# A change to a kernel

A Trainium2 kernel in raw Bass. Each change is traced through the code before it is run; then its result is given, and at the end why.

## The inputs

The reference program's inputs, by name, type and shape:

~~~text
x: float32 [64, 128, 128]
ctx_1024: float32 [64, 77, 128]
L0_attn_W_dq: float32 [128, 32]
L0_attn_W_uq: float32 [32, 128]
L0_attn_W_dkv: float32 [128, 32]
L0_attn_W_uk: float32 [32, 128]
L0_attn_W_uv: float32 [32, 128]
L0_attn_W_o: float32 [128, 128]
L0_xattn_ln_gamma: float32 [128]
L0_xattn_ln_beta: float32 [128]
L0_xattn_w_q: float32 [128, 1024]
L0_xattn_w_kv: float32 [128, 2048]
L0_xattn_w_out: float32 [1024, 128]
L0_xattn_b_out: float32 [128]
L0_xattn_gate: float32 [1]
L0_ffn_Wg: float32 [8, 128]
L0_ffn_W1: float32 [8, 352, 128]
L0_ffn_W2: float32 [8, 352, 128]
L0_ffn_W3: float32 [8, 128, 352]
L1_attn_Wq: float32 [128, 128]
L1_attn_Wk: float32 [128, 128]
L1_attn_Wv: float32 [128, 128]
L1_attn_Wo: float32 [128, 128]
L1_attn_bo: float32 [128]
L1_xattn_Wq: float32 [128, 128]
L1_xattn_bq: float32 [128]
L1_xattn_Wk: float32 [128, 128]
L1_xattn_bk: float32 [128]
L1_xattn_Wv: float32 [128, 128]
L1_xattn_bv: float32 [128]
L1_xattn_Wo: float32 [128, 128]
L1_xattn_bo: float32 [128]
L1_xattn_w1: float32 [64, 3]
L1_xattn_b1: float32 [64]
L1_xattn_w2: float32 [64, 64]
L1_xattn_b2: float32 [64]
L1_xattn_w3: float32 [1, 64]
L1_xattn_b3: float32 [1]
L1_ffn_router_w: float32 [128, 4]
L1_ffn_router_b: float32 [4]
L1_ffn_load_balancer: float32 [4]
L1_ffn_sw_w1: float32 [128, 512]
L1_ffn_sw_w3: float32 [128, 512]
L1_ffn_sw_w2: float32 [512, 128]
L1_ffn_me_eq_w: float32 [128, 128]
L1_ffn_me_eq_b: float32 [128]
L1_ffn_me_wv: float32 [128, 128]
L1_ffn_me_bv: float32 [128]
L1_ffn_me_wo: float32 [128, 128]
L1_ffn_me_bo: float32 [128]
L1_ffn_me_c1w: float32 [128, 256]
L1_ffn_me_c1b: float32 [256]
L1_ffn_me_c2w: float32 [256, 128]
L1_ffn_me_c2b: float32 [128]
L1_ffn_ce_syn_w: float32 [128, 128]
L1_ffn_ce_syn_b: float32 [128]
L1_ffn_ce_wv: float32 [128, 128]
L1_ffn_ce_bv: float32 [128]
L1_ffn_ce_wo: float32 [128, 128]
L1_ffn_ce_bo: float32 [128]
L1_ffn_ce_n1g: float32 [128]
L1_ffn_ce_n1b: float32 [128]
L1_ffn_ce_f1w: float32 [128, 256]
L1_ffn_ce_f1b: float32 [256]
L1_ffn_ce_f2w: float32 [256, 128]
L1_ffn_ce_f2b: float32 [128]
L1_ffn_ce_n2g: float32 [128]
L1_ffn_ce_n2b: float32 [128]
L1_ffn_ce_gen_w: float32 [128, 128]
L1_ffn_ce_gen_b: float32 [128]
L1_ffn_ml_w1: float32 [128, 512]
L1_ffn_ml_b1: float32 [512]
L1_ffn_ml_w2: float32 [512, 128]
L1_ffn_ml_b2: float32 [128]
~~~

## The kernel

This version passes the check below. Parts that the changes do not touch are left out, as marked.

~~~python
from contextlib import ExitStack
import numpy as np
import concourse.bass as bass
import concourse.mybir as mybir
F32 = mybir.dt.float32
F32R = mybir.dt.float32r
BF16 = mybir.dt.bfloat16
I32 = mybir.dt.int32
ALU = mybir.AluOpType
ACT = mybir.ActivationFunctionType
AX = mybir.AxisListType
P = 128
D = 128
HEADS = 16
HD = 8
GROUPS = 4
GROUP = 4
STRIP = 32
HALF = 64
EPS = 1e-5
MASKED = -1e30
UNROLL = 4
EXPERTS = 8
# ... lines 24 to 26 left out
class Slot:
    def __init__(self, t, odd, steps, fixed, ring):
        self.t, self.odd, self.steps, self.fixed, self.ring = t, odd, steps, fixed, ring
    def step(self, lag):
        if self.fixed and not 0 <= self.t - lag < self.steps:
            return None
        return self.t - lag, (self.odd - lag) % self.ring
# ... lines 34 to 45 left out
def wait(eng, sem, value):
    if not (isinstance(value, int) and value <= 0):
        eng.wait_ge(sem, value)
class Core:
    def __init__(self, nc, inputs, out, batches):
        self.nc, self.inp, self.out, self.B = nc, inputs, out, batches
# ... lines 52 to 116 left out
def scalars_of_four(c, pool, own, done, s, st, second, shift, begun=None):
# ... lines 118 to 124 left out
    half, minus_half, minus_one = (c.powers[:, k, :] for k in range(3))
# ... lines 126 to 137 left out
    nc.gpsimd.tensor_tensor(mean, both, half, ALU.mult)
# ... lines 139 to 178 left out
def self_attention(c, scale):
    nc, B = c.nc, c.B
    ctx, sb, ps, sem = stage_scope(c)
    with ctx:
        xn = sb("xn", [P, 2, D])
        xT = sb("xT", [P, 2, P])
        signed = [sb(f"signed_{n}", [P, GROUPS, P], F32R) for n in "qk"]
        q, k = (sb(n, [P, UNROLL, GROUP, P], F32R) for n in "qk")
        q_shift = sb("q_shift", [P, 2, GROUPS, P], F32R)
# ... lines 188 to 192 left out
        pad = sb("pad", [P, 2, GROUP, GROUPS, STRIP])
        e = sb("e", [P, 2, HEADS, P])
        oz = sb("oz", [P, 512])
# ... lines 196 to 198 left out
        ps_misc, ps_qk, ps_o, ps_z = ps("ps_misc"), ps("ps_qk"), ps("ps_o"), ps("ps_z")
        ps_x, ps_v, ps_oT, ps_y = (ps_misc[:, n * P:n * P + P] for n in range(4))
        ps_s = [ps(f"ps_s{i}") for i in range(GROUPS)]
        made = sem("made")
        names = ("xn_ready", "xT_ps", "xT_ready", "q_ps", "k_ps", "v_ps", "q_signed", "k_signed", "q_ready", "k_ready", "v_ready",
                 "nat_ps", "max_done", "own", "pad_ready", "pad_ps", "shift_ready", "sT_ps", "exp_done", "o_ps", "oz_ready",
                 "z_ps", "rz_ready", "o_ready", "oT_ps", "oT_ready", "y_ps", "x_done")
        (xn_ready, xT_ps, xT_ready, q_ps, k_ps, v_ps, q_signed, k_signed, q_ready, k_ready, v_ready,
         nat_ps, max_done, own, pad_ready, pad_ps, shift_ready, sT_ps, exp_done, o_ps, oz_ready,
         z_ps, rz_ready, o_ready, oT_ps, oT_ready, y_ps, x_done) = (sem(n) for n in names)
        four = sb("four", [P, 10, 4])
        stats_done, scaled, rated = sem("stats_done"), sem("scaled"), sem("rated")
        stats_in, in_scaled, in_rated = sem("stats_in"), sem("in_scaled"), sem("in_rated")
        block = ctx.enter_context(nc.Block())
        AHEAD = 8
        TURN, PROJECT, SCORE, SHIFT, WEIGH, VALUE, LAST, OUT = (AHEAD + n for n in range(1, 9))
        LAG = OUT
        def strip(t):
            return slice(STRIP * t, STRIP * t + STRIP)
        def half(t):
            return slice(HALF * t, HALF * t + HALF)
        def upto(sl, n):
# ... lines 221 to 254 stand in the diff
                    ins = nc.tensor.matmul(ps_qk[:, g * P:g * P + P], w[:, g, :], xT[:, u % 2, :], start=True, stop=True)
# ... lines 256 to 263 stand in the diff
                    wait(pe, v_ready, upto(sl, s + OUT - PROJECT))
                    nc.tensor.matmul(ps_y, oT[:, :], c.w["a0_o"][:, :], start=True, stop=True).then_inc(y_ps, 1)
                if projected:
                    s, u = projected
# ... lines 268 to 273 stand in the diff
                    wait(pe, o_ready, s + SHIFT - VALUE)
                    for g in range(GROUPS):
                        ins = nc.tensor.transpose(ps_z[:, g * P:g * P + P],
                                                  pad[:, u % 2, g, :, :].rearrange("p t r -> p (t r)"), c.ident[:, :])
                    ins.then_inc(pad_ps, 1)
                if at := sl.step(VALUE):
                    s, u = at
                    pe.wait_ge(exp_done, (s + 1) * GROUPS)
                    pe.wait_ge(v_ready, s + 1)
                    wait(pe, oz_ready, s)
                    for n in range(HEADS):
                        j, g = divmod(n, GROUPS)
                        h = GROUP * g + j
# ... lines 287 to 300 stand in the diff
                    wait(pe, xT_ready, upto(sl, s + LAST - TURN + 1))
                    wait(pe, x_done, s)
                    nc.tensor.transpose(ps_oT, o[:, u % 2, :], c.ident[:, :]).then_inc(oT_ps, 1)
                if projected:
# ... lines 305 to 310 stand in the diff
                if at := sl.step(VALUE):
                    s, u = at
                    pe.wait_ge(oz_ready, s + 1)
                    pe.wait_ge(shift_ready, upto(sl, s + VALUE - SHIFT + 1))
                    wait(pe, o_ready, s)
                    for j in range(GROUP):
                        ins = nc.tensor.transpose(ps_z[:, j * P:j * P + P], oz[:, j * P:j * P + P], c.ident[:, :])
                    ins.then_inc(z_ps, 1)
            run_slots(pe, slot, B, LAG)
        def grouped(bank):
            return bank[:, :].rearrange("p (g t) -> p g t", g=GROUPS)
        @block.scalar
        def _(act):
            act.wait_ge(made, 1)
# ... lines 325 to 332 stand in the diff
                                     ACT.Exp, scale=scale).then_inc(exp_done, 1)
            def slot(sl):
                weighed, projected = sl.step(WEIGH), sl.step(PROJECT)
                if projected:
                    s, u = projected
                    act.wait_ge(q_ps, s + 1)
# ... lines 339 to 363 stand in the diff
                    wait(act, k_ready, s)
# ... lines 365 to 378 stand in the diff
                    wait(act, xT_ps, s - 1)
                    nc.scalar.activation(xn[:, u % 2, :], c.x[:, s, :], ACT.Identity, scale=c.rstd[:, bass.ds(s, 1)],
                                         bias=c.shift[:, bass.ds(s, 1)]).then_inc(xn_ready, 1)
            run_slots(act, slot, B, LAG)
        @block.sync
        def _(sp):
            for name, tile in c.later:
                sp.dma_start(tile, c.inp[name]).then_inc(c.rest, 16)
            sp.wait_ge(made, 2)
            each = 17
            for n in range(CLEARS):
                sp.wait_ge(x_done, 2 * n + 1)
                for rows in (c.f0_x, c.f0_y):
                    sp.dma_start(rows.rearrange("(p r) d -> p r d", p=P)[:, n * each:n * each + each, :],
                                 zeros[:, :].unsqueeze(1).broadcast_to([P, each, D])).then_inc(c.cleared, 16)
            sp.wait_ge(c.cleared, 2 * 16 * CLEARS)
        @block.gpsimd
        def _(pool):
            nc.gpsimd.memset(v1[:, :, :, :], 1.0).then_inc(made, 1)
            nc.gpsimd.memset(zeros[:, :], 0.0).then_inc(made, 1)
            for s in range(0, B + 16, 4):
                if s < B:
                    pool.wait_ge(stats_in, s + 4)
                    scalars_of_four(c, pool, in_scaled, in_rated, s, four, False, True)
                if 0 <= (done := s - 16) < B - 4:
                    pool.wait_ge(stats_done, done + 4)
                    scalars_of_four(c, pool, scaled, rated, done, four, True, False)
        @block.vector
        def _(dve):
# ... lines 408 to 418 stand in the diff
            def parts(at, n, out, done, ready):
                s, u = at
                dve.wait_ge(done, s + 1)
                nc.vector.scalar_tensor_tensor(out=out[:, u, :, :], in0=grouped(ps_qk), scalar=c.w["a0_split"][:, 3 * n + 1:3 * n + 2],
# ... lines 423 to 436 stand in the diff
                    nc.vector.tensor_tensor(c.x[:, s, :], c.x[:, s, :], ps_y, ALU.add).then_inc(x_done, 1)
                if projected:
                    wait(dve, shift_ready, projected[0] - 3)
                    parts(projected, 0, q, q_signed, q_ready)
                if at := sl.step(SHIFT):
                    s, u = at
                    dve.wait_ge(pad_ps, s + 1)
# ... lines 444 to 449 stand in the diff
                    wait(dve, pad_ps, s - 1)
                    left = nmax[:, :]
                    for n in range(2):
                        nc.vector.tensor_copy(part[:, n, :], left).then_inc(own, 1)
                        dve.wait_ge(own, 4 * s + 2 * n + 1)
                        nc.vector.tensor_copy(pad[:, u % 2, :, :, 3 * HD + n], strips(part[:, n, :]))
                        nc.vector.tensor_tensor(rest[:, n, :], left, part[:, n, :], ALU.subtract).then_inc(own, 1)
                        left = rest[:, n, :]
                        dve.wait_ge(own, 4 * s + 2 * n + 2)
                    nc.vector.tensor_copy(pad[:, u % 2, :, :, 3 * HD + 2], strips(left)).then_inc(pad_ready, 1)
                if at := sl.step(OUT):
                    s, u = at
                    dve.wait_ge(x_done, s + 1)
                    nc.vector.bn_stats(c.stats[:, s, :], c.x[:, s, :]).then_inc(stats_done, 1)
                if projected:
                    wait(dve, sT_ps, 2 * (projected[0] - 3))
                    parts(projected, 1, k, k_signed, k_ready)
                if at := sl.step(VALUE):
                    s, u = at
                    dve.wait_ge(z_ps, s + 1)
                    z = ps_z[:, :].rearrange("p (j g r) -> p g j r", j=GROUP, g=GROUPS)
# ... lines 471 to 474 left out
                    nc.vector.tensor_tensor(o[:, u % 2, :].rearrange("p (g j d) -> p g j d", g=GROUPS, j=GROUP), z[:, :, :, 0:HD],
                                            heads.unsqueeze(3).broadcast_to([P, GROUPS, GROUP, HD]), ALU.mult).then_inc(o_ready, 1)
            run_slots(dve, slot, B, LAG)
def wide_weights(c):
    nc = c.nc
    ctx, sb, ps, sem = stage_scope(c)
    with ctx:
        bank = [ps(f"bank{n}") for n in range(4)]
        tg = sb("tg", [P, 1])
        ready, gated, a_hi, a_lo, v_hi, done = (sem(n) for n in ("ready", "gated", "a_hi", "a_lo", "v_hi", "done"))
# ... lines 485 to 491 left out
        def _(pe):
            pe.wait_ge(c.rest, c.rest_count)
            for h in range(HEADS):
                ins = nc.tensor.matmul(bank[h // 4][:, (h % 4) * P:(h % 4) * P + P], c.w["x0_k"][:, h, :], c.w["x0_q"][:, h, :],
                                       start=True, stop=True)
                if h % 4 == 3:
                    ins.then_inc(ready, 1)
        @block.scalar
        def _(act):
            act.wait_ge(c.rest, c.rest_count)
            nc.scalar.activation(tg[:, :], c.w["x0_gate"][:, :], ACT.Tanh).then_inc(gated, 1)
            nc.scalar.activation(c.x0_v[0][:, :], c.w["x0_v"][:, :], ACT.Copy).then_inc(v_hi, 1)
            for n in range(4):
                act.wait_ge(ready, n + 1)
                nc.scalar.activation(heads(c.x0_a[0], n), bank[n][:, :].rearrange("p (h d) -> p h d", h=4), ACT.Copy).then_inc(a_hi, 1)
# ... lines 507 to 518 left out
def cross_attention_wide(c):
    nc, B = c.nc, c.B
    K = c.keys
    DH = 64
    PAIRS = HEADS // 2
    BATCHES = 4
    BODY = 2 * BATCHES
    W = 4 * K
    ctx, sb, ps, sem = stage_scope(c)
    with ctx:
        xn, xT = sb("xn", [P, 2, D]), sb("xT", [P, 2, P])
# ... lines 530 to 538 left out
        p = sb("p", [P, 2, GROUPS, GROUP, K])
# ... lines 540 to 543 left out
        st, half, minus = sb("st", [P, 10, BATCHES]), sb("half", [P, BATCHES]), sb("minus", [P, BATCHES])
# ... lines 545 to 547 left out
        mask = sb("mask", [P, 2 * BATCHES - 1, EXPERTS], BF16)
        lead, row = sb("lead", [P, BATCHES]), sb("row", [P, 2, BATCHES])
        ps_s = ps("ps_s", (P, GROUPS, 512))
        ps_misc, ps_o = ps("ps_misc"), ps("ps_o")
        ps_x, ps_y, ps_rT = (ps_misc[:, n * P:n * P + P] for n in range(3))
# ... lines 553 to 555 left out
        names = ("xn_ready", "xT_ps", "xT_ready", "x_hi_ready", "x_lo_ready", "made_one", "raw_ready", "keys_hi_ready", "keys_lo_ready", "u_ps", "u_hi_ready",
                 "u_ready", "cx_raw_ready", "cx_hi_ready", "cx_lo_ready", "v_ps", "v_ready", "s_ps", "max_done", "d_ready",
                 "exp_done", "z_done", "rz_done", "p_ready", "pT_ps", "pT_ready", "o_ps", "oT_ready", "y_ps", "x_done", "biased")
        (xn_ready, xT_ps, xT_ready, x_hi_ready, x_lo_ready, made_one, raw_ready, keys_hi_ready, keys_lo_ready, u_ps, u_hi_ready,
         u_ready, cx_raw_ready, cx_hi_ready, cx_lo_ready, v_ps, v_ready, s_ps, max_done, d_ready,
         exp_done, z_done, rz_done, p_ready, pT_ps, pT_ready, o_ps, oT_ready, y_ps, x_done, biased) = (sem(n) for n in names)
# ... lines 562 to 573 left out
        NORM, TURN, SPLIT, SCORE, WEIGH, VALUE, LAST = 1, 2, 3, 4, 5, 6, 7
        ROUTE, RANK, PLACE, SCATTER = 11, 15, 16, 17
        LAG = SCATTER
        def products(out, left, right, ready):
            nc.tensor.matmul(out, left[0], right[0], start=True, stop=False)
            nc.tensor.matmul(out, left[0], right[1], start=False, stop=False)
            nc.tensor.matmul(out, left[1], right[0], start=False, stop=True).then_inc(ready, 1)
# ... lines 581 to 587 left out
        def _(pe):
            def scores(at):
                s, u = at
                pe.wait_ge(x_lo_ready, s + 1)
                wait(pe, d_ready, s)
                pe.wait_ge(u_ready, 4 * (s - u % 4 + 4))
                for g in range(GROUPS):
                    wait(pe, pT_ready, 4 * (s + SCORE - WEIGH - 1) + g + 1)
                    products(ps_s[:, g, 0:W], [t[:, u % 2, :] for t in x_part], [used(i, u, g) for i in range(2)], s_ps)
            def projected(at, some):
                s, u = at
                pe.wait_ge(keys_lo_ready, s - u % 4 + 4)
                for n in some:
                    if n < 2 and not (sl_fixed(at) and s <= WEIGH):
                        pe.wait_ge(v_ready, 2 * (s - WEIGH - 1) + n + 1)
# ... lines 603 to 607 left out
            def outputs(at, half):
                s, u = at
                if half == 0:
                    pe.wait_ge(pT_ready, (s + 1) * 4)
                    pe.wait_ge(v_ready, 2 * (s + 1))
                wait(pe, oT_ready, 2 * s + half)
                for n in range(PAIRS // 2):
                    for odd in range(2):
                        h = half * PAIRS + 2 * n + odd
                        ins = nc.tensor.matmul(ps_o[DH * odd:DH * odd + DH, n * P:n * P + P], v[:, u % 2, h * DH:h * DH + DH],
                                               pT[:, u % 2, h, :], start=True, stop=True)
                ins.then_inc(o_ps, 1)
            def transposes(at, groups):
                s, u = at
                for g in groups:
                    if g == 0:
                        pe.wait_ge(p_ready, s + 1)
                        scored = s + WEIGH - SCORE + 1
                        pe.wait_ge(d_ready, min(scored, B) if sl_fixed(at) else scored)
                    wait(pe, pT_ready, 4 * (s - 1) + g + 1)
                    for j in range(GROUP):
                        ins = nc.tensor.transpose(ps_s[0:K, g, j * P:j * P + P], p[:, u % 2, g, j, :], c.ident[:, :])
                    ins.then_inc(pT_ps, 1)
            def values(at, half):
                s, u = at
                pe.wait_ge(cx_lo_ready, s + 1)
                done = 4 * (s + WEIGH + 1) - 1 + half
                pe.wait_ge(u_ready, min(done, 4 * B) if sl_fixed(at) else done)
                wait(pe, v_ready, 2 * (s - 1) + half + 1)
                products(ps_u[half][0:K, :], [t[:, u % 2, :] for t in cx], [t[:, half * 512:half * 512 + 512] for t in c.x0_v], v_ps)
            def slot(sl):
                spread, valued = sl.step(WEIGH), sl.step(VALUE)
                if at := sl.step(SCORE):
                    scores(at)
                if at := sl.step(0):
                    projected(at, (0, 1))
# ... lines 644 to 652 left out
                if at := sl.step(LAST):
                    s, u = at
                    wait(pe, r_ready, s + LAST - ROUTE)
                    pe.wait_ge(oT_ready, 2 * (s + 1))
                    turned = s + LAST - TURN
                    wait(pe, xT_ready, min(turned, B) if sl.fixed else turned)
                    wait(pe, x_done, s)
# ... lines 660 to 662 left out
                if at := sl.step(0):
                    projected(at, (2, 3))
# ... lines 665 to 671 left out
                if at := sl.step(TURN):
                    s, u = at
                    pe.wait_ge(xn_ready, s + 1)
                    wait(pe, xT_ready, s)
                    wait(pe, x_done, s + TURN - LAST + 1)
                    nc.tensor.transpose(ps_x, xn[:, u % 2, :], c.ident[:, :]).then_inc(xT_ps, 1)
                if at := sl.step(ROUTE):
# ... lines 679 to 682 left out
                    wait(pe, x_done, min(s + ROUTE - LAST + 1, B) if sl.fixed else s + ROUTE - LAST + 1)
                    nc.tensor.transpose(ps_rT, xr[:, u, :], c.ident[:, :]).then_inc(rT_ps, 1)
                if (at := sl.step(PLACE)) and at[1] % BATCHES == 0:
                    s, u = at
                    ranked = s + PLACE - ROUTE
                    pe.wait_ge(r_ready, min(ranked, B) if sl.fixed else ranked)
                    pe.wait_ge(mask_ready, s + BATCHES)
                    wait(pe, pos_ready, s)
                    for n in range(BATCHES):
                        nc.tensor.matmul(ps_rank[:, 0:BATCHES, :], (c.w["x0_all"] if n else c.w["x0_less"])[:, :],
                                         mask[:, BATCHES - 1 - n:2 * BATCHES - 1 - n, :], start=n == 0, stop=n == BATCHES - 1)
                    for n in range(BATCHES):
                        ins = nc.tensor.matmul(ps_rank[:, BATCHES, :], c.w["x0_all"][:, :], mask[:, BATCHES - 1 + n, :], start=n == 0, stop=n == BATCHES - 1)
# ... lines 696 to 698 left out
        def _(act):
            def projected(at, some):
                s, u = at
                for n in some:
                    act.wait_ge(u_ps, 4 * s + n + 1)
                    nc.scalar.activation(made(0, u, n), ps_u[n % 2][:, 0:W].rearrange("p (b k) -> p b k", b=BATCHES),
                                         ACT.Copy).then_inc(u_hi_ready, 1)
            def outputs(at, half):
                s, u = at
                act.wait_ge(o_ps, 2 * s + half + 1)
                if half == 0:
                    wait(act, y_ps, s - 1)
                nc.scalar.activation(oT[:, u % 2, 4 * half:4 * half + 4, :], ps_o[:, :].rearrange("p (n q) -> p n q", n=4),
                                     ACT.Copy).then_inc(oT_ready, 1)
            def transposed(at, groups):
                s, u = at
                for g in groups:
                    act.wait_ge(pT_ps, 4 * s + g + 1)
                    if g == 0:
                        wait(act, o_ps, 2 * (s - 1))
                    nc.scalar.activation(pT[:, u % 2, GROUP * g:GROUP * g + GROUP, :],
                                         ps_s[0:K, g, :].rearrange("p (j q) -> p j q", j=GROUP), ACT.Copy).then_inc(pT_ready, 1)
            def values(at, half):
                s, u = at
                act.wait_ge(v_ps, 2 * s + half + 1)
                wait(act, o_ps, 2 * (s - 1))
                nc.scalar.activation(v[:, u % 2, half * 512:half * 512 + 512], ps_u[half][0:K, :], ACT.Copy).then_inc(v_ready, 1)
            def slot(sl):
                spread, valued = sl.step(WEIGH), sl.step(VALUE)
                if at := sl.step(0):
                    projected(at, (0, 1))
                if at := sl.step(ROUTE + 1):
# ... lines 731 to 734 left out
                    nc.scalar.activation(sc[:, u // BATCHES, u % BATCHES, :], ps_r, ACT.Copy).then_inc(r_ready, 1)
                if valued:
                    outputs(valued, 0)
                if at := sl.step(SCORE):
                    s, u = at
                    act.wait_ge(d_ready, s + 1)
                    nc.scalar.activation(p[:, u % 2, :, :, :], p[:, u % 2, :, :, :], ACT.Exp, scale=DH ** -0.5).then_inc(exp_done, 1)
                if at := sl.step(0):
                    projected(at, (2, 3))
# ... lines 744 to 754 left out
                if at := sl.step(TURN):
                    s, u = at
                    act.wait_ge(xT_ps, s + 1)
                    wait(act, x_lo_ready, s - 1)
                    nc.scalar.activation(xT[:, u % 2, :], ps_x, ACT.Identity, scale=c.w["x0_ln"][:, 0:1],
                                         bias=c.w["x0_ln"][:, 1:2]).then_inc(xT_ready, 1)
                if at := sl.step(ROUTE):
                    s, u = at
                    wait(act, r_ps, s - 1)
                    nc.scalar.activation(rT[:, u % 2, :], ps_rT, ACT.Copy).then_inc(rT_ready, 1)
                if (at := sl.step(PLACE)) and at[1] % BATCHES == 0:
                    wait(act, pos_read, at[0])
                    nc.scalar.activation(ranks[:, :, :], ps_rank, ACT.Copy).then_inc(pos_ready, BATCHES)
            run_slots(act, slot, B, LAG, BODY)
        @block.gpsimd
        def _(pool):
            nc.gpsimd.memset(half[:, :], 0.5).then_inc(made_one, 1)
# ... lines 772 to 774 left out
            def scalars(at):
# ... lines 776 to 788 left out
                nc.gpsimd.tensor_tensor(mean, both, half[:, :], ALU.mult)
# ... lines 790 to 798 left out
            def slot(sl):
                if at := sl.step(0):
                    s, u = at
                    if u % 4 == 0:
# ... lines 803 to 806 left out
                        nc.gpsimd.tensor_tensor(hi, raw[:, u // 4, :, :], one[:, :].unsqueeze(2).broadcast_to([P, BATCHES, K]), ALU.mult).then_inc(keys_hi_ready, 4)
                        pool.wait_ge(keys_hi_ready, s + 4)
                        nc.gpsimd.tensor_tensor(lo, raw[:, u // 4, :, :], hi.bitcast(F32), ALU.subtract).then_inc(keys_lo_ready, 4)
                if sl.fixed and sl.t == SPLIT:
                    scalars_of_four(c, pool, late_scaled, late_rated, B - 4, st, True, False, 0)
                if at := sl.step(WEIGH):
# ... lines 813 to 816 left out
                    nc.gpsimd.tensor_tensor(wide, wide, rz[:, :].unsqueeze(2).broadcast_to([P, HEADS, K]), ALU.mult).then_inc(p_ready, 1)
# ... lines 818 to 839 left out
                if at := sl.step(TURN):
                    s, u = at
                    pool.wait_ge(xn_ready, s + 1)
# ... lines 843 to 855 left out
        def _(dve):
            def projected(at, some):
# ... lines 858 to 872 left out
            def rank(at):
# ... lines 874 to 888 left out
                nc.vector.tensor_tensor(mask[:, BATCHES - 1:, :], top1[:, :, :], top2[:, :, :], ALU.add).then_inc(mask_ready, BATCHES)
# ... lines 890 to 903 left out
            def slot(sl):
                if at := sl.step(WEIGH):
                    s, u = at
                    dve.wait_ge(exp_done, s + 1)
# ... lines 908 to 912 left out
                if at := sl.step(SCORE):
# ... lines 914 to 918 left out
                    nc.vector.tensor_reduce(each, data, AX.X, ALU.max).then_inc(max_done, 1)
                if at := sl.step(0):
                    projected(at, (0, 1))
                if at := sl.step(SCORE):
                    s, u = at
                    dve.wait_ge(max_done, s + 1)
# ... lines 925 to 933 left out
                if at := sl.step(LAST):
# ... lines 935 to 937 left out
                    nc.vector.tensor_tensor(c.x[:, s, :], c.x[:, s, :], ps_y, ALU.add).then_inc(x_done, 1)
                    dve.wait_ge(x_done, s + 1)
# ... lines 940 to 942 left out
                if at := sl.step(NORM):
# ... lines 944 to 946 left out
                    wait(dve, xT_ps, s - 1)
                    nc.vector.tensor_scalar(xn[:, u % 2, :], c.x[:, s, :], c.mean[:, bass.ds(s, 1)], c.rstd[:, bass.ds(s, 1)],
                                            ALU.subtract, ALU.mult).then_inc(xn_ready, 1)
# ... lines 950 to 954 left out
def top_two(c, dve, own, base, score, sel, gt, ge, rank, tri, out):
    nc = c.nc
    T, E = score.shape[1], score.shape[2]
    other = score.unsqueeze(2).broadcast_to([P, T, E, E])
    mine = score.unsqueeze(3).broadcast_to([P, T, E, E])
    behind, ahead = (tri[:, n, :, :].unsqueeze(1).broadcast_to([P, T, E, E]) for n in range(2))
# ... lines 961 to 964 left out
    nc.vector.tensor_tensor(ge, ge, ahead, ALU.mult).then_inc(own, 1)
# ... lines 966 to 971 left out
def sparse_experts(c):
    nc, B = c.nc, c.B
    E, H = EXPERTS, 352
    EACH = 4
    LISTS = B // EACH
# ... lines 977 to 979 left out
    HALF = 12582912.0
    ctx, sb, ps, sem = stage_scope(c)
    with ctx:
# ... lines 983 to 1004 left out
        ps_x, ps_g, ps_u = ([ps(f"ps_{n}{i}") for i in range(2)] for n in "xgu")
# ... lines 1006 to 1019 left out
        UP, TURN, DOWN = 2, 3, 4
# ... lines 1021 to 1041 left out
        def _(sp):
# ... lines 1043 to 1047 left out
            def slot(t, k, i):
                if (b := block_of(t, i, 0)) is not None:
                    row = nc.values_load(at_row[0:1, bass.ds(b, 1)], engines=[sp.engine], min_val=0, max_val=last_row,
                                         skip_runtime_bounds_check_because="a block's number is below that of the regions' blocks")
                    wait(sp, xT_ps, b - 3)
# ... lines 1053 to 1061 left out
        def _(pe):
# ... lines 1063 to 1071 left out
            def slot(t, k, i):
                if (b := block_of(t, i, UP)) is not None:
# ... lines 1074 to 1078 left out
                    for w, bank, taken, ready in ((0, ps_g, sg_ready, g_ps), (1, ps_u, act_ready, u_ps)):
# ... lines 1080 to 1083 left out
                        nc.tensor.matmul(out, x_lo[:, u, :], w_hi[w][:, bass.ds(up, H)], start=False, stop=True).then_inc(ready, 1)
# ... lines 1085 to 1094 left out
                if (b := block_of(t, i, 0)) is not None:
                    pe.wait_ge(got_in[k % 4], 16 * fourth(k, i, 0) + 16)
                    wait(pe, lo_ready, b - 1)
                    nc.tensor.transpose(ps_x[k % 2][:, 0:P], xin[:, k % 4, :], c.ident[:, :]).then_inc(xT_ps, 1)
# ... lines 1099 to 1107 left out
        def _(act):
            for n in range(2):
                if n == 1:
                    act.wait_ge(raw_in, 16)
                nc.scalar.activation(w_hi[n][:, :], raw[n][:, :], ACT.Copy).then_inc(split_hi, 1)
            act.wait_ge(padded, 1)
            nc.scalar.activation(warm[:, :], act_in[:, 0, H:H + 1], ACT.Silu)
            def slot(t, k, i):
# ... lines 1116 to 1120 left out
                if (b := block_of(t, i, 0)) is not None:
                    act.wait_ge(xT_ps, b + 1)
                    wait(act, u_ps, b - 1)
                    nc.scalar.activation(x_hi[:, k % 2, :], ps_x[k % 2][:, 0:P], ACT.Copy).then_inc(hi_ready, 1)
                if (b := block_of(t, i, TURN)) is not None:
                    act.wait_ge(aT_ps, b + 1)
                    wait(act, y_ps, b - 1)
                    nc.scalar.activation(aT[:, (k - TURN) % 2, :], ps_t[:, 0:3 * P], ACT.Copy).then_inc(aT_ready, 1)
# ... lines 1129 to 1152 left out
        def _(dve):
# ... lines 1154 to 1179 left out
            upto = run[1][:, :, 4:]
# ... lines 1181 to 1187 left out
            pair = [P, 2, LISTS * E]
# ... lines 1189 to 1226 left out
def attention_over_heads(c):
    nc, B = c.nc, c.B
    A = P // HEADS
    ctx, sb, ps, sem = stage_scope(c)
    with ctx:
        xn, xT = sb("xn", [P, 2, D]), sb("xT", [P, 2, P])
# ... lines 1233 to 1239 left out
        ps_x, ps_qkv, ps_y = ps("ps_x"), ps("ps_qkv"), ps("ps_y")
        ps_s = [ps(f"ps_s{i}") for i in range(2)]
# ... lines 1242 to 1244 left out
        (xn_ready, xT_ps, xT_ready, qkv_ps, qkv_ready, qk_ready, s_ps, top_done, dif_ready, exp_done,
         z_done, rz_done, ev_done, sums_done, o_ready, r_ready, y_ps, x_done, biased) = (sem(n) for n in names)
        block = ctx.enter_context(nc.Block())
        TURN, PROJECT, MULTIPLY, SCORE, WEIGH, SPREAD, LAST = 1, 2, 3, 4, 5, 6, 7
# ... lines 1249 to 1263 left out
        def _(pe):
            def slot(sl):
# ... lines 1266 to 1273 left out
                if at := sl.step(TURN):
                    s, u = at
                    pe.wait_ge(xn_ready, s + 1)
                    wait(pe, xT_ready, s)
                    nc.tensor.transpose(ps_x[:, 0:P], xn[:, u % 2, :], c.ident[:, :]).then_inc(xT_ps, 1)
# ... lines 1279 to 1283 left out
                if at := sl.step(LAST):
                    s, u = at
                    pe.wait_ge(r_ready, s + 1)
                    wait(pe, x_done, s)
# ... lines 1288 to 1292 left out
        def _(act):
            def slot(sl):
                if at := sl.step(TURN):
                    s, u = at
                    act.wait_ge(xT_ps, s + 1)
# ... lines 1298 to 1387 left out
def cross_and_experts(c):
    nc, B = c.nc, c.B
    K = c.keys
# ... lines 1391 to 1395 left out
    W = 4 * K
    T, E = 4, 4
# ... lines 1398 to 1401 left out
    with ctx:
        spare = c.w["a1_qkv"][:, :].rearrange("p (n t) -> p n t", n=3)
        xT, oT, t_bias = spare[:, 0:2, :], spare[:, 2, :], c.w["a1_b"]
        xn, qT, kT = sb("xn", [P, 2, D]), sb("qT", [P, 2, P]), sb("kT", [P, 2, K])
# ... lines 1406 to 1410 left out
        oz, rz, o = sb("oz", [P, 512]), sb("rz", [P, HEADS]), sb("o", [P, 2, D])
# ... lines 1412 to 1428 left out
        half, minus = sb("half", [P, 2, T]), sb("minus", [P, 2, T])
# ... lines 1430 to 1433 left out
        ps_s = ps("ps_s", (P, GROUPS, 512))
        ps_m, ps_o, ps_h, ps_d = ps("ps_m"), ps("ps_o"), ps("ps_h"), ps("ps_d")
        ps_x, ps_q, ps_k, ps_v = ps_m[:, 0:P], ps_m[:, P:2 * P], ps_m[:, 2 * P:2 * P + K], ps_m[0:K, 3 * P:4 * P]
# ... lines 1437 to 1460 left out
        TURN, PROJECT, SCORE, WEIGH, SQUARE = 1, 2, 3, 4, 5
        GATE = GRP + SQUARE
        TEMPER = GATE + 1
        SPREAD, VALUE, LAST = TEMPER + 1, TEMPER + 2, TEMPER + 3
        OPEN = LAST + T + 1
        SLOTS = 4 * (TILES - 1) + OPEN + 8
        def strip(t):
            return slice(STRIP * t, STRIP * t + STRIP)
        def step(t, lag):
            return t - lag if 0 <= t - lag < B else None
# ... lines 1471 to 1510 left out
        rows = {u: n for n, u in enumerate((k, j) for t in range(SLOTS) for k, j in ((0, tile(t, GATED)), (1, tile(t, SECOND + 1))) if j is not None)}
# ... lines 1512 to 1740 left out
        def _(act):
# ... lines 1742 to 1786 left out
            for t in range(SLOTS):
                k = gated(t)
                spread = step(t, SPREAD)
                def turned(groups):
                    for r in groups:
                        act.wait_ge(pT_ps, GROUPS * spread + r + 1)
                        nc.scalar.activation(pT[:, GROUP * r:GROUP * r + GROUP, :],
                                             ps_s[0:K, r, :].rearrange("p (j q) -> p j q", j=GROUP), ACT.Copy).then_inc(pT_ready, 1)
# ... lines 1795 to 1855 left out
        def _(pool):
# ... lines 1857 to 1882 left out
            for t in range(SLOTS):
# ... lines 1884 to 1925 left out
                if (first := tile(t, OPENED)) is not None:
                    pool.wait_ge(compared, first + 1)
                    behind, ahead = (c.w["tri4"][:, n, :, :].unsqueeze(1).broadcast_to([P, T, E, E]) for n in range(2))
# ... lines 1929 to 1941 left out
        def _(dve):
# ... lines 1943 to 2026 left out
            for t in range(SLOTS):
                experts(t, -1)
                if (s := step(t, SCORE)) is not None:
# ... lines 2030 to 2035 left out
                    scores = ps_s[:, :, 0:W].rearrange("p g (j k) -> p g j k", j=GROUP)
# ... lines 2037 to 2093 left out
def chain_weights(c):
    nc, f = c.nc, c.f1
    ctx, sb, ps, sem = stage_scope(c)
    with ctx:
# ... lines 2098 to 2102 left out
        m_ps, m_done, v_ps, v_done, o_ps, o_done, b_ps, b_done, r_ps, r_done, hi_done, lo_done = (
# ... lines 2104 to 2162 left out
def latent_weights(c):
    nc = c.nc
    ctx, sb, ps, sem = stage_scope(c)
    with ctx:
        pq = [ps(f"p{n}") for n in range(3)]
        ready, cleared = sem("ready"), sem("cleared")
# ... lines 2169 to 2191 left out
def decoder(nc, inp, out, batches):
    c = Core(nc, inp, out, batches)
    B = batches
# ... lines 2195 to 2197 left out
    with whole, most, sorting, first, start, tail, folding:
# ... lines 2199 to 2232 left out
        c.ident, c.ident16, c.ones_row = c.w["ident"], c.w["a0_ident16"], c.w["ones_row"]
        c.mask_q, c.mask_k = c.w["a0_mask_q"], c.w["a0_mask_k"]
# ... lines 2235 to 2240 left out
        c.cleared = whole.enter_context(nc.semaphore("cleared_rows"))
# ... lines 2242 to 2275 left out
def constants():
    bf = mybir.dt.np(BF16)
    r = np.arange(P)
    strip = r % STRIP
    block = (strip[:, None] // HD == np.arange(GROUP)).astype(np.float32)
    row = HALF * np.arange(2)[:, None] + r[:, None, None] % HALF
    behind, ahead = (np.where(hidden, MASKED, 0.0).astype(bf) for hidden in (r > row, r < row))
# ... lines 2283 to 2289 left out
def layouts(inputs):
# ... lines 2291 to 2311 left out
    rows = lambda b: np.broadcast_to(b[None], (P, D))
    t["x0_bias"] = rows(a["L0_xattn_b_out"])
    t["x0_gate"] = np.broadcast_to(a["L0_xattn_gate"][None], (P, 1))
    E, H = a["L0_ffn_W1"].shape[:2]
# ... lines 2316 to 2377 left out
    B = arrays["x"].shape[0]
# ... lines 2379 to 2383 left out
~~~

## The check

Each version is built for the chip and then run in the instruction-level simulator with its race detector on. The run must end, and the outputs must be finite and agree with the reference within bounds. A version can fail by a data race, a semaphore race, a deadlock, NaN or inf, wrong values, a read of memory that it has not written, or a refusal by the build. The simulator fills memory that was never written with NaN and refuses most reads of bytes that still belong to an earlier tile.

## Change 1, to the kernel above

~~~diff
--- before.py
+++ after.py
@@ -221,34 +221,45 @@
             return min(n, B) if sl.fixed else n
         @block.tensor
         def _(pe):
-            def masked(mask, ready):
-                for pair in range(2):
-                    for n in range(2):
-                        for rows in range(2):
-                            out = ps_s[2 * pair + rows][half(n), :].rearrange("p (t k) -> p t k", t=GROUP)
-                            ins = nc.tensor.matmul(out, c.ident16[half(rows), half(rows)],
-                                                   mask[half(rows), n, :].unsqueeze(1).broadcast_to([HALF, GROUP, P]),
-                                                   start=False, stop=True)
-                    ins.then_inc(ready, 1)
-            def scores(at):
+            def natural(at, g, j):
                 s, u = at
-                wait(pe, exp_done, (s + SCORE - WEIGH) * GROUPS)
-                pe.wait_ge(q_ready, s + 1)
-                pe.wait_ge(k_ready, s + 1)
+                nc.tensor.matmul(ps_s[g][:, j * P:j * P + P], q[strip(g), u, j, :], k[strip(g), u, j, :],
+                                 start=j == 0, stop=False)
+            def turned(at, g, j):
+                s, u = at
+                nc.tensor.matmul(ps_s[g][:, j * P:j * P + P], k[strip(g), u, j, :], q_shift[strip(g), u % 2, j, :],
+                                 start=j == 0, stop=False)
+            def masked(pair, mask, ready):
+                for n in range(2):
+                    for rows in range(2):
+                        out = ps_s[2 * pair + rows][half(n), :].rearrange("p (t k) -> p t k", t=GROUP)
+                        ins = nc.tensor.matmul(out, c.ident16[half(rows), half(rows)],
+                                               mask[half(rows), n, :].unsqueeze(1).broadcast_to([HALF, GROUP, P]),
+                                               start=False, stop=True)
+                ins.then_inc(ready, 1)
+            def crossed(sl, pair):
+                scored, weighed = sl.step(SCORE), sl.step(WEIGH)
+                if scored:
+                    s, u = scored
+                    pe.wait_ge(q_ready, s + 1)
+                    pe.wait_ge(k_ready, s + 1)
+                    wait(pe, exp_done, GROUPS * (s + SCORE - WEIGH) + 2 * pair)
+                if weighed:
+                    s, u = weighed
+                    pe.wait_ge(shift_ready, s + 1)
+                    ahead = s + WEIGH - SCORE
+                    pe.wait_ge(max_done, GROUPS * B if sl.fixed and ahead >= B else GROUPS * ahead + 2 * pair)
                 for j in range(GROUP):
-                    for g in range(GROUPS):
-                        nc.tensor.matmul(ps_s[g][:, j * P:j * P + P], q[strip(g), u, j, :], k[strip(g), u, j, :],
-                                         start=j == 0, stop=False)
-                masked(c.mask_q, nat_ps)
-            def shifted(sl, at):
-                s, u = at
-                pe.wait_ge(max_done, GROUPS * upto(sl, s + WEIGH - SCORE + 1))
-                pe.wait_ge(shift_ready, s + 1)
-                for j in range(GROUP):
-                    for g in range(GROUPS):
-                        nc.tensor.matmul(ps_s[g][:, j * P:j * P + P], k[strip(g), u, j, :], q_shift[strip(g), u % 2, j, :],
-                                         start=j == 0, stop=False)
-                masked(c.mask_k, sT_ps)
+                    if scored:
+                        natural(scored, 2 * pair, j)
+                        natural(scored, 2 * pair + 1, j)
+                    if weighed:
+                        turned(weighed, 2 - 2 * pair, j)
+                        turned(weighed, 3 - 2 * pair, j)
+                if scored:
+                    masked(pair, c.mask_q, nat_ps)
+                if weighed:
+                    masked(1 - pair, c.mask_k, sT_ps)
             def project(at, w):
                 s, u = at
                 for g in range(GROUPS):
@@ -256,8 +267,7 @@
                 return ins
             def slot(sl):
                 projected = sl.step(PROJECT)
-                if at := sl.step(SCORE):
-                    scores(at)
+                crossed(sl, 0)
                 if at := sl.step(OUT):
                     s, u = at
                     pe.wait_ge(oT_ready, s + 1)
@@ -268,6 +278,12 @@
                     pe.wait_ge(xT_ready, s + 1)
                     wait(pe, k_ready, s)
                     project(projected, c.a0_q).then_inc(q_ps, 1)
+                if at := sl.step(TURN):
+                    s, u = at
+                    pe.wait_ge(xn_ready, s + 1)
+                    wait(pe, v_ready, s - 1)
+                    wait(pe, x_done, s + TURN - LAST)
+                    nc.tensor.transpose(ps_x, xn[:, u % 2, :], c.ident[:, :]).then_inc(xT_ps, 1)
                 if at := sl.step(SHIFT):
                     s, u = at
                     pe.wait_ge(pad_ready, s + 1)
@@ -287,14 +303,7 @@
                         ins = nc.tensor.matmul(ps_o[strip(g), j * P:j * P + P], v1[:, u, h, :], e[:, u % 2, h, :],
                                                start=True, stop=True)
                     ins.then_inc(o_ps, 1)
-                if at := sl.step(TURN):
-                    s, u = at
-                    pe.wait_ge(xn_ready, s + 1)
-                    wait(pe, v_ready, s - 1)
-                    wait(pe, x_done, s + TURN - LAST)
-                    nc.tensor.transpose(ps_x, xn[:, u % 2, :], c.ident[:, :]).then_inc(xT_ps, 1)
-                if at := sl.step(WEIGH):
-                    shifted(sl, at)
+                crossed(sl, 1)
                 if at := sl.step(LAST):
                     s, u = at
                     pe.wait_ge(o_ready, s + 1)
@@ -305,6 +314,8 @@
                     s, u = projected
                     pe.wait_ge(q_ready, s + 1)
                     project(projected, c.a0_k).then_inc(k_ps, 1)
+                if projected:
+                    s, u = projected
                     wait(pe, xT_ready, upto(sl, s + PROJECT - TURN + 1))
                     wait(pe, oT_ready, s + PROJECT - LAST + 1)
                     nc.tensor.matmul(ps_v, xT[:, u % 2, :], c.a0_v[:, :], start=True, stop=True).then_inc(v_ps, 1)
@@ -325,8 +336,8 @@
             def exponential(at, g):
                 s, u = at
                 if g % 2 == 0:
-                    act.wait_ge(sT_ps, 2 * s + 1 + g // 2)
-                if g == 0:
+                    act.wait_ge(sT_ps, 2 * s + 2 - g // 2)
+                if g == 2:
                     wait(act, o_ps, s - 1)
                 nc.scalar.activation(e[:, u % 2, GROUP * g:GROUP * g + GROUP, :],
                                      ps_s[g][:, :].rearrange("p (t q) -> p t q", t=GROUP),
@@ -339,25 +350,25 @@
                     wait(act, q_ready, s)
                     nc.scalar.activation(signed[0][:, :, :], grouped(ps_qk), ACT.Identity, scale=c.w["a0_split"][:, 0:1],
                                          bias=c.w["a0_split"][:, 2:3]).then_inc(q_signed, 1)
-                if at := sl.step(VALUE):
-                    s, u = at
-                    act.wait_ge(o_ps, s + 1)
-                    wait(act, z_ps, s)
-                    nc.scalar.activation(oz[:, :], ps_o[:, :], ACT.Copy).then_inc(oz_ready, 1)
                 if at := sl.step(TURN):
                     s, u = at
                     act.wait_ge(xT_ps, s + 1)
                     wait(act, v_ps, s - 1)
                     nc.scalar.activation(xT[:, u % 2, :], ps_x, ACT.Copy).then_inc(xT_ready, 1)
                 if weighed:
-                    exponential(weighed, 0)
+                    exponential(weighed, 2)
+                if weighed:
+                    exponential(weighed, 3)
+                if at := sl.step(VALUE):
+                    s, u = at
+                    act.wait_ge(o_ps, s + 1)
+                    wait(act, z_ps, s)
+                    nc.scalar.activation(oz[:, :], ps_o[:, :], ACT.Copy).then_inc(oz_ready, 1)
                 if at := sl.step(LAST):
                     s, u = at
                     act.wait_ge(oT_ps, s + 1)
                     wait(act, y_ps, s)
                     nc.scalar.activation(oT[:, :], ps_oT, ACT.Copy).then_inc(oT_ready, 1)
-                if weighed:
-                    exponential(weighed, 1)
                 if projected:
                     s, u = projected
                     act.wait_ge(k_ps, s + 1)
@@ -365,14 +376,14 @@
                     nc.scalar.activation(signed[1][:, :, :], grouped(ps_qk), ACT.Identity, scale=c.w["a0_split"][:, 3:4],
                                          bias=c.w["a0_split"][:, 5:6]).then_inc(k_signed, 1)
                 if weighed:
-                    exponential(weighed, 2)
+                    exponential(weighed, 0)
+                if weighed:
+                    exponential(weighed, 1)
                 if projected:
                     s, u = projected
                     act.wait_ge(v_ps, s + 1)
                     wait(act, o_ps, s - 3)
                     nc.scalar.activation(v1[:, u, :, 0:HD], ps_v.rearrange("p (h d) -> p h d", d=HD), ACT.Copy).then_inc(v_ready, 1)
-                if weighed:
-                    exponential(weighed, 3)
                 if at := sl.step(AHEAD):
                     s, u = at
                     act.wait_ge(in_rated, s + 1)
@@ -408,11 +419,10 @@
             nc.vector.memset(pad[:, :, :, :, :], 0.0)
             def strips(t):
                 return t.rearrange("p (t j) -> p j t", t=GROUPS)
-            def maxima(at):
+            def maxima(at, pair):
                 s, u = at
-                for g in range(GROUPS):
-                    if g % 2 == 0:
-                        dve.wait_ge(nat_ps, 2 * s + 1 + g // 2)
+                dve.wait_ge(nat_ps, 2 * s + 1 + pair)
+                for g in range(2 * pair, 2 * pair + 2):
                     nc.vector.tensor_reduce(nmax[:, GROUP * g:GROUP * g + GROUP],
                                             ps_s[g][:, :].rearrange("p (t k) -> p t k", t=GROUP),
                                             AX.X, ALU.max, negate=True).then_inc(max_done, 1)
@@ -423,14 +433,14 @@
                                                in1=signed[n][:, :, :].bitcast(F32), op0=ALU.mult, op1=ALU.add).then_inc(ready, 1)
             def slot(sl):
                 scored, projected = sl.step(SCORE), sl.step(PROJECT)
+                if scored:
+                    maxima(scored, 0)
                 if at := sl.step(0):
                     s, u = at
                     for n, (low, high) in enumerate(c.x_parts):
                         if sl.fixed and (s == low or s == LAG + 3 and low > s):
                             dve.wait_ge(c.x_in[n], 16)
                     nc.vector.bn_stats(c.stats[:, s, :], c.x[:, s, :]).then_inc(stats_in, 1)
-                if scored:
-                    maxima(scored)
                 if at := sl.step(OUT):
                     s, u = at
                     dve.wait_ge(y_ps, s + 1)
@@ -444,6 +454,8 @@
                     wait(dve, sT_ps, 2 * (s - 1))
                     nc.vector.tensor_tensor(q_shift[:, u % 2, :, :], q[:, u, :, :].bitcast(F32), grouped(ps_z),
                                             ALU.add).then_inc(shift_ready, 1)
+                if scored:
+                    maxima(scored, 1)
                 if scored:
                     s, u = scored
                     dve.wait_ge(max_done, (s + 1) * GROUPS)
~~~

### Trace

1. Hunks in order.
 - PE helpers: `scores` and `shifted` become `natural`, `turned`, `masked(pair, ...)` and `crossed(sl, pair)`. They touch `ps_s[0..3]`, `q`, `k`, `q_shift`, `nat_ps`, `sT_ps`, `exp_done`, `max_done`, `q_ready`, `k_ready` and `shift_ready`.
 - PE slot: `crossed(sl, 0)` at the head. TURN (`ps_x` in bank `ps_misc`) moves ahead of SHIFT. `crossed(sl, 1)` comes after VALUE. The `if projected` is split.
 - ACT `exponential`: `sT_ps` thresholds flipped, and the `o_ps` wait moves to g == 2.
 - ACT slot: order is now q, xT, exp 2, exp 3, oz, oT, k, exp 0, exp 1, v.
 - DVE: `maxima` takes a pair. Pair 0 is at the head; pair 1 follows the SHIFT step.

2. Lags are TURN 9, PROJECT 10, SCORE 11, SHIFT 12, WEIGH 13, VALUE 14, LAST 15 and OUT 16. In slot t the scored batch is S = t-11 and the weighed batch is W = S-2. Banks 0 and 1 see natural(S), max(S,0), turned(W), exp 0/1(W). Banks 2 and 3 see turned(W), exp 2/3(W), natural(S), max(S,1).

3. Does natural(S) into banks 0/1 follow exp 0/1 of W-1? The wait is `GROUPS * (s + SCORE - WEIGH) + 2 * pair` = 4(S-2) = 4W. Each batch gives four increments, so 4W covers all of W-1. For pair 1 it is 4W+2. ACT issues g = 2, 3 first, so those two increments are exactly the reads of banks 2 and 3. Trips: S=0 gives -8 and -6, skipped; S=2, W=0 gives 0 and 2; S=10 gives 32 and 34. The counts fit the new exponential order.

4. Does turned(W) follow the maxima? `ahead` = S. Pair 0 waits for `max_done` 4S, all of S-1, including max(S-1,1), which read banks 2/3. Pair 1 waits for 4S+2, which is max(S,0) on banks 0/1. In the tail `ahead >= B` gives 4B, the final total.

5. In steady state, turned(W) into banks 2/3 also needs exp 2/3 of W-1. The previous slot's pair 1 wait on 4(W-1)+2 gives it. What happens once `scored` is None?
 - Slot B+11, W=B-2. The previous slot was still scored, so pair 0 is covered. Pair 1 needs exp 0/1 of B-3. VALUE runs before `crossed(sl, 1)` with s=B-3 and `pe.wait_ge(exp_done, (s + 1) * GROUPS)` = 4(B-2). Covered.
 - Slot B+12, W=B-1. Pair 0 needs exp 2/3 of B-2, that is 4(B-2)+2, and no wait on `exp_done` asks for it before the new matmuls. Is there another path? At the end of slot B+11 the z transposes execute `pe.wait_ge(oz_ready, s + 1)` with s=B-3. ACT issues the oz copy of B-3 after exp 2 and exp 3 of B-2. The Trainium skill's PSUM page gives ScalarE a strict FIFO queue, and engine-attached increments fire at completion. The kernel already trusts a later increment for earlier work on DVE: the `pad` copies without an increment are published by `pad_ready`. The path therefore holds, though indirectly.
 - Pair 1 of slot B+12: VALUE with s=B-2 waits for 4(B-1). Covered.

6. Exponential thresholds. `masked(1 - pair, c.mask_k, sT_ps)` gives 2W+1 for banks 2/3 and 2W+2 for 0/1. ACT waits for `2 * s + 2 - g // 2`: g=2 gives 2s+1 and g=0 gives 2s+2. The first overwrite of `e[:, u % 2]` is now g=2, and it carries `wait(act, o_ps, s - 1)`, which covers the reader of s-2. For `nat_ps`, pair 0 gives 2S+1 and pair 1 gives 2S+2, matching `2 * s + 1 + pair`.

7. Operand reuse. The k write for t-10 replaces t-14, last read by turned in slot t-1; the wait `sT_ps` 2(t-13) covers both halves. The q write replaces t-14 and waits for `shift_ready` t-13. The `q_shift` write of t-12 replaces t-14 and waits for 2(t-13). `nmax[0:8]` is rewritten at the head of the next slot; its reads were completed through the `own` waits in the split. The pad code still waits for `max_done` (s+1)*4, after both halves.

8. Bank `ps_misc` with TURN moved. OUT writes `ps_y` after `oT_ready` and after `v_ready` t-10. TURN then waits for `x_done` s-6 = t-15, which is this slot's DVE read of `ps_y`, and for `v_ready` t-10. LAST waits for `xT_ready` t-8, this slot's read of `ps_x`. The v matmul waits for `oT_ready` t-14, this slot's read of `ps_oT`. Each writer follows every reader. `ps_z` is still handed over by `o_ready` and `shift_ready`, and `ps_qk` by `k_ready` and `q_ready`.

9. Is there a cycle?
 - `crossed(sl, 1)` on PE needs exp 2/3(W). ACT reaches them after q signed (needs `q_ps`, earlier on PE) and xT (needs `xT_ps`, and TURN is now earlier on PE). It needs sT 2W+1 from `crossed(sl, 0)` and `o_ps` of W-2, from the previous slot.
 - It also needs max(S,0), first on DVE.
 - TURN needs `x_done`; DVE reaches OUT after max(S,0) and the statistics. `xn_ready` for t-9 came in slot t-1.
 - DVE's q parts need `q_signed`, and its SHIFT needs `pad_ps`; PE gives `pad_ps` before `crossed(sl, 1)`. Then max(S,1) follows.
 - ACT oz needs `o_ps`, ahead of `crossed(sl, 1)`. ACT oT and k need PE work after it, and that work needs nothing from exp 0/1 of this slot.
 - ACT v waits for `o_ps` t-13, this slot's VALUE.
 No cycle appears, in the prologue (scored only) or in the tail.

10. Accumulation groups. Each bank has one group open: `start=j == 0`, then j=1..3 on disjoint columns with cleared bits, then the masks with start False. Interleaving touches other banks only, so no flag clears a live group. Mask rows and columns keep their old pairing with banks 2*pair+rows.

11. Row tiles. The PSUM page warns that TensorE writes from different row tiles must not hit one bank together. In steady state turned 0/1 occupy rows 0-63 before the bank 2 mask uses those rows. In the first two scored slots and the last two weighed slots, bank 2 gets strip 64-95 and, one matmul later, a mask from rows 0-63. Can they overlap? On silicon row tiles of one tiling mode run concurrently though matmuls complete in order; here the strip matmul takes 32 rows and the mask 64. The Trainium skill does not say that the simulator models this between two TensorE instructions. This remains a residual risk, not a printed failure.

12. Weighing. The counts, bank hand-overs, buffers and engine order all close. The riskiest new access is turned(B-1) into banks 2/3 in slot B+12. It is closed by `pe.wait_ge(oz_ready, s + 1)` of the previous slot, with exp 2/3 ahead of oz on ACT. Behind it come the row-tile adjacency in edge slots and `run_slots`, which is left out. The forecast is a pass.

Verdict before the run: it passes the check (chance of passing: 83 in 100).

### Result

The version passed the check.

## Why change 1 passed

A near version deadlocked:

~~~text
DeadlockException: Deadlock detected!
simulate(): machine quiescent with 12 timeline(s) still parked — deadlock:
  Core 0: PE waits for ACT, ACT waits for PE.
  The program has branches, so an instruction said to be still to come may never run.
  Core 0: PE is stuck at I-306 (EventSemaphore, just before kernel.py:226): a0_exp_done (Sem126) is 0 and must be >= 2. ACT I-2998 (Activation, kernel.py:342) would add 1, but comes 2 instructions after I-2995, where ACT is stuck; 95 more instructions would add to it.
[cut]
~~~

From that version to this one (the hunks that bear on the fault; 2 others are left out):

~~~diff
--- before.py
+++ after.py
@@ -279,4 +279,10 @@
                     wait(pe, k_ready, s)
                     project(projected, c.a0_q).then_inc(q_ps, 1)
+                if at := sl.step(TURN):
+                    s, u = at
+                    pe.wait_ge(xn_ready, s + 1)
+                    wait(pe, v_ready, s - 1)
+                    wait(pe, x_done, s + TURN - LAST)
+                    nc.tensor.transpose(ps_x, xn[:, u % 2, :], c.ident[:, :]).then_inc(xT_ps, 1)
                 if at := sl.step(SHIFT):
                     s, u = at
@@ -287,5 +293,4 @@
                                                   pad[:, u % 2, g, :, :].rearrange("p t r -> p (t r)"), c.ident[:, :])
                     ins.then_inc(pad_ps, 1)
-                crossed(sl, 1)
                 if at := sl.step(VALUE):
                     s, u = at
@@ -299,10 +304,5 @@
                                                start=True, stop=True)
                     ins.then_inc(o_ps, 1)
-                if at := sl.step(TURN):
-                    s, u = at
-                    pe.wait_ge(xn_ready, s + 1)
-                    wait(pe, v_ready, s - 1)
-                    wait(pe, x_done, s + TURN - LAST)
-                    nc.tensor.transpose(ps_x, xn[:, u % 2, :], c.ident[:, :]).then_inc(xT_ps, 1)
+                crossed(sl, 1)
                 if at := sl.step(LAST):
                     s, u = at
@@ -351,9 +351,4 @@
                     nc.scalar.activation(signed[0][:, :, :], grouped(ps_qk), ACT.Identity, scale=c.w["a0_split"][:, 0:1],
                                          bias=c.w["a0_split"][:, 2:3]).then_inc(q_signed, 1)
-                if at := sl.step(VALUE):
-                    s, u = at
-                    act.wait_ge(o_ps, s + 1)
-                    wait(act, z_ps, s)
-                    nc.scalar.activation(oz[:, :], ps_o[:, :], ACT.Copy).then_inc(oz_ready, 1)
                 if at := sl.step(TURN):
                     s, u = at
@@ -363,4 +358,11 @@
                 if weighed:
                     exponential(weighed, 2)
+                if weighed:
+                    exponential(weighed, 3)
+                if at := sl.step(VALUE):
+                    s, u = at
+                    act.wait_ge(o_ps, s + 1)
+                    wait(act, z_ps, s)
+                    nc.scalar.activation(oz[:, :], ps_o[:, :], ACT.Copy).then_inc(oz_ready, 1)
                 if at := sl.step(LAST):
                     s, u = at
@@ -368,6 +370,4 @@
                     wait(act, y_ps, s)
                     nc.scalar.activation(oT[:, :], ps_oT, ACT.Copy).then_inc(oT_ready, 1)
-                if weighed:
-                    exponential(weighed, 3)
                 if projected:
                     s, u = projected
~~~

The easiest thing to break was the new PE wait inside `crossed(sl, 1)`: `wait(pe, exp_done, GROUPS * (s + SCORE - WEIGH) + 2 * pair)`. It makes PE wait, in the middle of a slot, for two exponentials that ACT issues in that same slot. Everything from PE that ACT must pass before them therefore has to come earlier on PE.

In the passing version PE issues TURN, SHIFT and VALUE before `crossed(sl, 1)`. ACT issues `exponential(weighed, 2)` and `exponential(weighed, 3)` after only the signed q and xT copies, ahead of oz and oT.

The near version had `crossed(sl, 1)` before VALUE and TURN. Its message says PE needs `a0_exp_done` >= 2 while it is 0. Only pair 1 asks for 2: 4(2-2)+2, so S=2, W=0, slot 13. ACT's exponential stands 2 instructions behind the stuck I-2995. That instruction is likely the xT step's `act.wait_ge(xT_ps, s + 1)`, because oz and oT have no batch in slot 13; the message does not name its semaphore. The transpose that would raise `xT_ps` stood on PE after `crossed(sl, 1)`.

In later slots the near order would also close cycles through `o_ps` (oz before exp 2) and `oT_ps` (oT before exp 3); not run. The rule comes from the code's waits and the message: each queue stops at its first unmet wait.

The trace in hindsight. Step 9 decided it: it names exp 2/3(W) as the mid-slot need, notes that TURN is "now earlier on PE", and places oz's `o_ps` ahead of `crossed(sl, 1)` and oT behind exp 2/3. These are the edges the near version closed. Steps 3 and 6 supply the matching counts, 4W+2 and 2W+1.



The result settles for the simulator the indirect tail path of step 5 (`oz_ready` behind exp 2/3 of B-2). It also settles that `run_slots`, left out and named as a doubt in step 12, does not upset the order in this check. The row-tile adjacency of step 11 raised no failure in the simulator.

To carry over. When a change makes one engine wait in mid-slot for work another engine does in the same slot, list every wait the second engine meets before that work, check that the first engine issues each producer of its own ahead of its own new wait, and follow a producer on a third engine back through that engine's waits in the same way.
